# A change to a kernel

A Trainium2 kernel in raw Bass. Each change is traced through the code before it is run; then its result is given, and at the end why.

## The inputs

From the reference program:

~~~python
kernel_name = 'mk_gnn_ffn_d2_gnn_r32_cc86c4'
~~~

The reference program's inputs, by name, type and shape:

~~~text
x: float32 [256, 512]
src: int32 [4352]
dst: int32 [4352]
edge_attr_512: float32 [4352, 512]
L0_gnn_W: float32 [512, 512]
L0_gnn_b: float32 [512]
L0_gnn_diffusion_weights: float32 [4]
L0_ffn_Wr: float32 [512, 4]
L0_ffn_br: float32 [4]
L0_ffn_Wgate: float32 [4, 512, 4]
L0_ffn_bgate: float32 [4, 4]
L0_ffn_W1: float32 [16, 512, 64]
L0_ffn_W3: float32 [16, 512, 64]
L0_ffn_W2: float32 [16, 64, 512]
L1_gnn_path_coeffs: float32 [64]
L1_gnn_path_indices: int32 [64, 3]
L1_ffn_controller: float32 [512, 16, 4]
L1_ffn_f1: float32 [512, 16, 4, 32]
L1_ffn_f2: float32 [16, 4, 32, 512]
~~~

## The kernel

This version passes the check below. Parts that the changes do not touch are left out, as marked.

~~~python
import concourse.bass as bass
from concourse import mybir
from contextlib import ExitStack
def graph_and_experts(nc, x, src, dst, edge, gnn_w, gnn_b, diff_w, wr, br, wgate, bgate,
                      w1, w3, w2, coef, paths, ctrl, f1, f2, out):
    F32, BF16, I32 = mybir.dt.float32, mybir.dt.bfloat16, mybir.dt.int32
    ALU, ACT, AX = mybir.AluOpType, mybir.ActivationFunctionType, mybir.AxisListType
    P = 128
    N, D = x.shape
    H = N // P
    KC = D // P
    E = src.shape[0]
    T = E // P
    NP = coef.shape[0]
    U = 32
    NS = D // U
    G = wr.shape[1]
    EX = wgate.shape[1]
    HC = w2.shape[0] // P
    STEPS = diff_w.shape[0] - 1
    TG = 16
    NG = N // TG
    ES = ctrl.shape[1]
    FC = f2.shape[0] // P
    EQ = ES // FC
    FE = P // EQ
    PH = P // TG
    ROWQ = 4
    RQ = P // ROWQ
    EQX = EX // ROWQ
    QF = FC // EQ
    GR = 32 // TG
    NR = P // 32
    BLOCKS = [10, 14, 10]
    FIRST = [0, 10, 24]
    KEPT = [8, 6, 4]
    PT = 4
    PE_TILES = 8
    PT2 = [k - PT for k in KEPT]
    ROW_PATHS = -(-NP // 3)
    COL_PATHS = -(-NP // 6)
    assert NS ** 6 <= 2 ** 24
    LEAD, REST_LEAD = 6, 11
    NB = len(BLOCKS)
    QT = -(-PE_TILES // 4)
    BMAX = max(BLOCKS)
    LATE = FIRST[2]
    SLOTS = 12
    OWN_SLOTS, XN_SLOTS, PART_SLOTS = 5, 2, 3
    DR = 5
    BEHIND = 14
    DIRECT = [0, 2, 0]
    SUMS_LEAD = 8
    FREE_SLOTS = 2
    SPLIT = 7
    KEPT_AT = BLOCKS[2] - KEPT[2] - (BLOCKS[2] - SPLIT)
    SPLIT_ROWS = 2
    OH_A, OH_B = 7, 9
    STEP_W = N + 2
    assert sum(BLOCKS) == T and STEPS == 3
    with ExitStack() as ctx:
        def sb(name, shape, dt=F32):
            return ctx.enter_context(nc.sbuf_tensor(name, shape, dt))
        def sem(name):
            return ctx.enter_context(nc.semaphore(name))
        psum = ctx.enter_context(nc.psum_tensor("psum", [P, 8 * 512], F32))
        bank = [psum[:, i * 512:(i + 1) * 512] for i in range(8)]
        def product_sums(room, n, k):
            b = room.bitcast(mybir.dt.uint8).rearrange("p (s e) -> p s e", e=4 * n)
            return b[:, bass.ds(k, 1), :].rearrange("p o e -> p (o e)").bitcast(F32)
        def path_sums(k):
            return product_sums(psum[:, 4 * 512:], PT * U, k)
        def more_sums(b, k):
            return product_sums(psum[:, 0:NS * PT2[b] * U], PT2[b] * U, k)
        def carve(base, dt_size=4):
# ... lines 76 to 92 left out
            return take
        xs = sb("xs", [P, H, D])
        xn = sb("xn", [P, H, D])
        edges = sb("edges", [P, T, D])
        src_t = sb("src_t", [P, H, PE_TILES * P], BF16)
        xn_rows = nc.dram_tensor("xn_rows", [N, D], F32, kind="Internal").ap()
        big = sb("big", [P, (2 * BLOCKS[0] + BLOCKS[1] + BLOCKS[1] - KEPT[1]) * D + T * STEP_W // 2 + 2 * T + 3 * NP])
        prod = sb("prod", [P, OWN_SLOTS, BMAX, U])
        dst_oh = sb("dst_oh", [P, DR, N])
        xparts = sb("xparts", [P, 3, H, D], BF16)
        ident = sb("ident", [P, P])
        iota_w = sb("iota_w", [P, STEP_W], BF16)
        iota_b = iota_w[:, 0:N]
        node_id = sb("node_id", [P, H])
        zero_b = sb("zero_b", [P, P], BF16)
        tie = sb("tie", [P, P])
        take = carve(sb("row_room", [P, EQ + P // EQ + 2 * PH + GR + 2 * P])[:])
        set_of, row_sets, row_group, group_of, pair_of, set_wide, group_wide = (
            take([n]) for n in (EQ, P // EQ, PH, PH, GR, P, P))
        select = sb("select", [P, QF * P], BF16)[:]
        coef_b = sb("coef_b", [P, NP])
        path_w = sb("path_w", [1, ROW_PATHS + 2 * COL_PATHS], I32)
        idx_f = sb("idx_f", [P, 3, T])
        stats = sb("stats", [P, H, 6])
        mv = sb("mv", [P, H, 2])
        rstd = sb("rstd", [P, H])
        shift = sb("shift", [P, 1])
        root = sb("root", [P, H + 1])
        rinv = sb("rinv", [P, H, 1])
        rinv2 = sb("rinv2", [P, H, 1])
        eps = sb("eps", [P, 1])
        small = prod[:].rearrange("p s t u -> p (s t u)")
        def extra_slots(room, n):
            return room[:, 0:n * BMAX * U].rearrange("p (s t u) -> p s t u", s=n, u=U)
        slots = [prod[:, i] for i in range(OWN_SLOTS - FREE_SLOTS, OWN_SLOTS)]
        slots += [extra_slots(xn[:].rearrange("p h d -> p (h d)"), XN_SLOTS)[:, i] for i in range(XN_SLOTS)]
        slots += [prod[:, i] for i in range(OWN_SLOTS - FREE_SLOTS)]
        for room, n in ((xparts[:].rearrange("p k h d -> p (k h d)").bitcast(F32), PART_SLOTS),
                        (src_t[:].rearrange("p h n -> p (h n)").bitcast(F32), SLOTS - OWN_SLOTS - XN_SLOTS - PART_SLOTS)):
            slots += [extra_slots(room, n)[:, i] for i in range(n)]
        def slot(n):
            return slots[n % SLOTS]
        def direct(b, p):
            return p < DIRECT[b]
# ... lines 137 to 158 left out
        def edges_of(b):
            lo = FIRST[b] if b < NB - 1 else 0
            return edges[:, lo:lo + BLOCKS[b], :]
# ... lines 162 to 170 left out
        rsum = take([H, 1])
# ... lines 172 to 210 left out
        def load_words(engine, lo, n):
            regs = [engine.alloc_register(f"{engine.engine.name}_word{load_words.made + i}") for i in range(n)]
            load_words.made += n
            engine.load(regs, path_w[0:1, lo:lo + n])
            return [engine.snap(r, donate=True, min_val=0, max_val=NS ** 6 - 1) for r in regs]
        load_words.made = 0
        def moved(engine, value, top):
            reg = engine.alloc_register(f"{engine.engine.name}_moved{load_words.made}")
            load_words.made += 1
            engine.reg_mov(reg, value)
            return engine.snap(reg, donate=True, min_val=0, max_val=top)
        def move_word(engine, words, i):
            words[i] = moved(engine, words[i], NS ** 6 - 1)
        def column(word, field):
            v = word
            if field:
                v = v // NS ** field
            if field < 5:
                v = v % NS
            return nc.s_assert_within(v, 0, NS - 1,
                                      skip_runtime_bounds_check_because="segment numbers are below the segments")
        def segment(ap, seg):
            b = ap.bitcast(mybir.dt.uint8).rearrange("p t (s u) -> p t s u", u=4 * U)
            return b[:, :, bass.ds(seg, 1), :].rearrange("p t o u -> p t (o u)").bitcast(mybir.dt.float32)
        def first_column(words, p):
            return column(words[p % ROW_PATHS], 2 * (p // ROW_PATHS))
        def out_column(words, p):
            return column(words[p % ROW_PATHS], 2 * (p // ROW_PATHS) + 1)
        def single_column(words, p):
            return column(words[p // 6], p % 6)
        def scatter_order(b):
            tiles = [FIRST[b] + i % BLOCKS[b] for i in range(KEPT[b], KEPT[b] + BLOCKS[b])]
            return [(FIRST[b] + i, t) for i, t in enumerate(tiles)]
        def tile_sums(b, t):
            i = t - FIRST[b]
            return kept_sums[b][:, i, :] if i < KEPT[b] else rest_sums[b][:, i - KEPT[b], :]
        def scatter_paths(b):
            n = BLOCKS[b - 1] if b else 0
            return [1 + i * (NP - 4) // n for i in range(n)]
        scatter_tile = {n: t for b in range(NB) for n, t in scatter_order(b)}
        split_tiles = [t for _, t in scatter_order(NB - 1)][BLOCKS[NB - 1] - SPLIT:]
        def gather_bank(t):
            return bank[(0, 1, 2, 4, 5, 6, 7, 3)[t % 8]]
        def sum_banks(b):
            return [4, 5, 6, 7] + list(range(PT2[b]))
        def banks_before(b):
            return sum(len(sum_banks(i)) for i in range(b))
        def rows_bank(q, h):
            return bank[(6, 7, 0, 1, 2, 3, 4, 5)[H * q + h]]
        def y_rows(i):
            k, r = divmod(i, NR)
            return yT[:, 2 * k:2 * k + 2].rearrange("p k c (h r n) -> p h (k c) r n", h=H, r=NR)[:, :, :, r, :]
        def f1_sb(kc):
            return f1_parts[kc // 2][:, kc % 2, :]
        def f2_sb(c):
            return f2_lo[:, c, :] if c < 6 else f2_hi[:, c - 6, :]
        x_in, idx_in, w_in, w1_in, w3_in, w2_in = (sem(n) for n in
                                                   ("x_in", "idx_in", "w_in", "w1_in", "w3_in", "w2_in"))
        edge_in = [sem(f"edge_in{b}") for b in range(NB)]
        ctrl_in, f1_in, f2_in, f2b_in, small_in, stored = (sem(n) for n in ("ctrl_in", "f1_in", "f2_in", "f2b_in", "small_in", "stored"))
        bias_in, path_in, packed = sem("bias_in"), sem("path_in"), sem("packed")
        made = sem("made")
        const = sem("const")
        chain = sem("chain")
        var_ready, root_ready = sem("var_ready"), sem("root_ready")
        xn_ready, xn_act, centred = sem("xn_ready"), sem("xn_act"), sem("centred")
        xnT_ps, xnT_a, xnT_v = sem("xnT_ps"), sem("xnT_a"), sem("xnT_v")
        idx_ready, onehot = sem("idx_ready"), sem("onehot")
        steps_v, steps_a, dst_hot = sem("steps_v"), sem("steps_a"), sem("dst_hot")
        shift_v, shift_a = sem("shift_v"), sem("shift_a")
        h_ps, h_ready = sem("h_ps"), sem("h_ready")
        bc_ps, bc_copied, src_made = sem("bc_ps"), sem("bc_copied"), sem("src_made")
        cnt_ps, link_ready, sym_ps, adj_ready = (sem(n) for n in ("cnt_ps", "link_ready", "sym_ps", "adj_ready"))
        cmat_ready, s2_ps, s3_ps, series_ready, series2_ready = (
            sem(n) for n in ("cmat_ready", "s2_ps", "s3_ps", "series_ready", "series2_ready"))
        diff_ps, inv_ready, rows_scaled = sem("diff_ps"), sem("inv_ready"), sem("rows_scaled")
        logit_ps, route_in, exp_done, tw_ready, twT_ps, twT_ready = (
            sem(n) for n in ("logit_ps", "route_in", "exp_done", "tw_ready", "twT_ps", "twT_ready"))
# ... lines 289 to 310 left out
        def by_vector(t):
            return t % 3 == 2
        def halves(ap):
            return ap.rearrange("(h p) f -> p h f", p=P)
        def rows(ap):
            return ap.rearrange("(c p) n -> p c n", p=P)
        edge_v = edge.rearrange("(p t) f -> p t f", p=P)
        @block.sync
        def _(sp):
            sp.dma_start(idx_i[:, 0], src.rearrange("(p t) -> p t", p=P)).then_inc(idx_in, 16)
            sp.dma_start(idx_i[:, 1], dst.rearrange("(p t) -> p t", p=P)).then_inc(idx_in, 16)
            sp.dma_start(xs[:], halves(x)).then_inc(x_in, 16)
            sp.dma_start(w_sb, rows(gnn_w)).then_inc(w_in, 16)
            sp.dma_start(bias_b, gnn_b.rearrange("(o n) -> o n", o=1).broadcast_to([P, D])).then_inc(bias_in, 16)
            sp.dma_start(dw_b, diff_w.rearrange("(o n) -> o n", o=1).broadcast_to([P, STEPS + 1])).then_inc(bias_in, 16)
            sp.dma_start(route_bias[:, 0:G], br.rearrange("(o n) -> o n", o=1).broadcast_to([P, G])).then_inc(small_in, 16)
            sp.dma_start(route_bias[:, G:], bgate.rearrange("(o n) -> o n", o=1).broadcast_to([P, EX])).then_inc(small_in, 16)
            sp.dma_start(w_cat[:, :, 0:G], rows(wr)).then_inc(small_in, 16)
            sp.dma_start(w_cat[:, :, G:], rows(wgate)).then_inc(small_in, 16)
            sp.dma_start(coef_b[:], coef.rearrange("(o n) -> o n", o=1).broadcast_to([P, NP])).then_inc(small_in, 16)
            sp.dma_start(path_i, paths.rearrange("(o n) k -> o n k", o=1)).then_inc(path_in, 16)
            sp.dma_start(w1_sb, rows(w1)).then_inc(w1_in, 16)
            sp.dma_start(w3_sb, rows(w3)).then_inc(w3_in, 16)
            sp.dma_start(w2_sb, rows(w2)).then_inc(w2_in, 16)
            for b in range(NB - 1):
                sp.dma_start(edges_of(b), edge_v[:, FIRST[b]:FIRST[b] + BLOCKS[b], :]).then_inc(edge_in[b], 16)
            for h in range(H):
                sp.wait_ge(xn_ready, H + h + 2)
                sp.dma_start(xn_rows[h * P:(h + 1) * P, :], xn[:, h, :]).then_inc(xn_out, 16)
            for i in range(BLOCKS[2] // 2):
                sp.wait_ge(mults, NP + 6 * i)
                sp.dma_start(edges_of(2)[:, 2 * i:2 * i + 2, :], edge_v[:, LATE + 2 * i:LATE + 2 * i + 2, :])\
                    .then_inc(edge_in[NB - 1], 16)
            sp.wait_ge(mults, NP * (NB - 1))
            sp.dma_start(ctrl_sb, rows(ctrl)).then_inc(ctrl_in, 16)
            w = f1.shape[1] // 2
            for i in range(2 * KC):
                sp.wait_ge(mults, NP * (NB - 1) + 4 + 5 * i)
                sp.dma_start(f1_sb(i // 2)[:, i % 2 * w:(i % 2 + 1) * w], rows(f1)[:, i // 2, i % 2 * w:(i % 2 + 1) * w])\
                    .then_inc(f1_in, 16)
            for i in range(0, 6, 2):
                sp.wait_ge(mults, NP * (NB - 1) + 44 + 3 * i)
                sp.dma_start(f2_lo[:, i:i + 2, :], rows(f2)[:, i:i + 2, :]).then_inc(f2_in, 16)
            sp.wait_ge(mults, NP * NB)
            sp.dma_start(f2_hi, rows(f2)[:, 6:FC, :]).then_inc(f2b_in, 16)
            for i, (h, lo, hi) in enumerate(((0, 0, D), (1, 0, D // 2), (1, D // 2, D))):
                sp.wait_ge(fin, i + 1)
                sp.dma_start(halves(out)[:, h, lo:hi], xs[:, h, lo:hi]).then_inc(stored, 16)
            sp.wait_ge(stored, 16 * 3)
        @block.gpsimd
        def _(pool):
            def eye_of(ap, base, made_at):
                pool.wait_ge(made, made_at)
                return nc.gpsimd.affine_select(out=ap, in_=ap, compare_op=ALU.not_equal, fill=1.0, base=base,
                                               pattern=[[-1, ap.shape[-1]]], channel_multiplier=1)
            nc.gpsimd.memset(ident[:], 0.0).then_inc(made, 1)
            nc.gpsimd.memset(ident_b, 0.0).then_inc(made, 1)
            nc.gpsimd.memset(eye, 0.0).then_inc(made, 1)
            nc.gpsimd.memset(zero_b[:], 0.0).then_inc(const, 1)
            nc.gpsimd.iota(iota_w[:], pattern=[[1, STEP_W]], base=0, channel_multiplier=0,
                           allow_small_or_imprecise_dtypes=True).then_inc(const, 1)
            nc.gpsimd.iota(node_id[:], pattern=[[P, H]], base=0, channel_multiplier=1,
                           allow_small_or_imprecise_dtypes=True).then_inc(const, 1)
            nc.gpsimd.memset(eps[:], 1e-5).then_inc(const, 1)
            eye_of(ident[:], 0, 1).then_inc(const, 1)
            eye_of(ident_b, 0, 2).then_inc(const, 1)
            for h in range(H):
                eye_of(eye[:, h, :], P * h, 3).then_inc(const, 1)
            pool.wait_ge(xn_act, 1)
            pool.wait_ge(xn_ready, H + 1)
            nc.gpsimd.memset(spread, 0.0).then_inc(made, 1)
            for j in range(ROWQ):
                pool.wait_ge(made, 4 + j)
                nc.gpsimd.affine_select(out=spread, in_=spread, compare_op=ALU.not_equal, fill=1.0, base=-j * (RQ + EQX),
                                        pattern=[[-1, EQX], [0, HC * P // EX]], channel_multiplier=1)\
                    .then_inc(sel_ready if j == ROWQ - 1 else made, 1)
            def gather_rows(b):
                if b == 0:
                    pool.wait_ge(xn_out, 16 * H)
                for i in range(0 if b else PE_TILES, BLOCKS[b]):
                    n = FIRST[b] + i - FIRST[1]
                    if n >= 4:
                        pool.wait_ge(mults, 3 * (n - 3))
                    nc.gpsimd.indirect_dma_start(
                        out=rows_of[b][:, i, :], out_offset=None, in_=xn_rows,
                        in_offset=bass.IndirectOffsetOnAxis(ap=idx_i[:, 0, FIRST[b] + i:FIRST[b] + i + 1], axis=0))\
                        .then_inc(row_in[b], 16)
            pool.wait_ge(cnt_ps, 1)
            nc.gpsimd.memset(rest_sums[0], 0.0).then_inc(cleared[0], 1)
            nc.gpsimd.memset(rest_sums[1][:, 4:, :], 0.0).then_inc(cleared[1], 1)
            pool.wait_ge(hid, HC // 2)
            nc.gpsimd.memset(select, 0.0).then_inc(made, 1)
            nc.gpsimd.iota(tie[:].rearrange("p (g t) -> p g t", t=TG), pattern=[[0, PH], [1, TG]], base=0,
                           channel_multiplier=0, allow_small_or_imprecise_dtypes=True).then_inc(sel_ready, 1)
            se_v = select.rearrange("k (c g e) -> k c g e", g=PH, e=EQ)
            for h in range(H):
                pool.wait_ge(made, 8 + h)
                nc.gpsimd.affine_select(out=se_v, in_=se_v, compare_op=ALU.not_equal, fill=1.0, base=-ES * h,
                                        pattern=[[-EQ, FC], [0, PH], [-1, EQ]], channel_multiplier=1)\
                    .then_inc(sel_ready if h else made, 1)
            gather_rows(0)
            gather_rows(1)
            gather_rows(2)
        @block.scalar
        def _(act):
            def root_of_variance(n, h):
                act.wait_ge(var_ready, H * n + h + 1)
                scale = rinv2[:, h, :] if n == 1 else 1.0
                nc.scalar.activation(root[:, h:h + 1], mv[:, h, 1:2], ACT.Sqrt, bias=eps[:], scale=scale).then_inc(root_ready, 1)
            def normalise_first(n, of):
                act.wait_ge(centred, n)
                nc.scalar.activation(xn[:, 0, :], of[:, 0, :], ACT.Identity, bias=shift[:], scale=rstd[:, 0:1]).then_inc(xn_act, 1)
            def copy_xnT(stage, to, h):
                act.wait_ge(xnT_ps, (0, 2, 5)[stage] + h + 1)
                chunks = KC if stage == 0 or h == 0 else KC // 2
                nc.scalar.activation(to[:, 0:chunks, h * P:(h + 1) * P],
                                     bank[h][:, 0:chunks * P].rearrange("p (c n) -> p c n", n=P), ACT.Copy).then_inc(xnT_a, 1)
            act.wait_ge(const, 4)
            def copy_broadcast(lo, hi):
                for q in range(lo, hi):
                    n = min(4, PE_TILES - 4 * q) * P
                    act.wait_ge(bc_ps, q + 1)
                    nc.scalar.activation(src_bc[:, q * 512:q * 512 + n], bank[6 + q % 2][:, 0:n], ACT.Copy)\
                        .then_inc(bc_copied, 1)
            nc.scalar.activation(root[:, H:H + 1], eps[:], ACT.Sqrt)
            scalar_tiles = [t for t in range(T) if not by_vector(t)]
            def make_steps(lo, hi):
                for t in scalar_tiles[lo:hi]:
                    nc.scalar.activation(steps[:, t, :], iota_w[:], ACT.Sign, bias=idx_f[:, 2, t:t + 1], scale=-1.0)\
                        .then_inc(steps_a, 1)
            act.wait_ge(idx_ready, 3)
            make_steps(0, 8)
            for h in range(H):
                root_of_variance(0, h)
            copy_broadcast(0, 2)
            make_steps(8, 12)
            for h in range(H):
                copy_xnT(0, xnT, h)
            make_steps(12, T)
            copy_broadcast(2, QT)
            act.wait_ge(cnt_ps, 1)
            nc.scalar.activation(shifted[:, 0, :], bank[4][:, 1:N + 1], ACT.Copy).then_inc(shift_a, 1)
            act.wait_ge(inv_ready, 1)
            for h in range(H):
                nc.scalar.activation(xs[:, h, :], xs[:, h, :], ACT.Copy, scale=rsum[:, h, :]).then_inc(rows_scaled, 1)
            root_of_variance(1, 0)
            normalise_first(1, xs)
            root_of_variance(1, 1)
            for h in range(H):
                copy_xnT(1, xnT, h)
            act.wait_ge(route_in, 1)
            nc.scalar.activation(small[:, 0:40], small[:, 0:40], ACT.Exp).then_inc(exp_done, 1)
            for c in range(HC):
                act.wait_ge(up_ps, c + 1)
                if c >= 2:
                    act.wait_ge(hid, c - 1)
                nc.scalar.activation(gate[c % 2], bank[2 + c % 4][:, 0:N], ACT.Silu).then_inc(gated, 1)
            act.wait_ge(packed, 3)
            words = load_words(act, ROW_PATHS, COL_PATHS)
            act.wait_ge(dst_hot, T)
            for n in range(DR):
                nc.scalar.activation(dst_oh[:, n, :], dst_ohb[:, scatter_tile[n], :], ACT.Copy).then_inc(dst_made, 1)
            nc.scalar.activation(root[:, H:H + 1], eps[:], ACT.Sqrt)
            for h in range(H):
                root_of_variance(2, h)
                act.wait_ge(xn_ready, H + h + 2)
                nc.scalar.activation(xparts[:, 0, h, :], xn[:, h, :], ACT.Copy).then_inc(part_a, 1)
                act.wait_ge(part_r, 2 * h + 1)
                nc.scalar.activation(xparts[:, 1, h, :], rest[:, h, :], ACT.Copy).then_inc(part_a, 1)
            def copy_gathered(t):
                act.wait_ge(gat_ps, t + 1)
                nc.scalar.activation(x1g[0][:, t, :], gather_bank(t), ACT.Copy).then_inc(gathered, 1)
            def one_hot(n):
                act.wait_ge(scattered, n - DR + 1)
                nc.scalar.activation(dst_oh[:, n % DR, :], dst_ohb[:, scatter_tile[n], :], ACT.Copy).then_inc(dst_made, 1)
            def scattered_at(n):
                b = max(i for i in range(NB) if FIRST[i] <= n)
                return NP * (b + 1) + scatter_paths(b + 1)[n - FIRST[b]]
            def scale(n):
                b, p = n // NP, n % NP
                if p == DIRECT[b]:
                    act.wait_ge(edge_in[b], 16 if b < NB - 1 else 16 * (BLOCKS[b] // 2))
                if b and (p % 6 == 0 or p == DIRECT[b]):
                    move_word(act, words, p // 6)
# ... lines 495 to 503 left out
                nc.scalar.activation(slot(n)[:, 0:BLOCKS[b], :],
                                     segment(edges_of(b), single_column(words, p)),
                                     ACT.Copy, scale=coef_b[:, p:p + 1]).then_inc(scaled, 1)
            def copy_sums(b, lo, hi):
                if b >= 2:
# ... lines 509 to 525 left out
            for n in range(FREE_SLOTS + XN_SLOTS, NP * NB):
# ... lines 527 to 537 left out
                if not direct(b, p):
                    scale(n)
                if b == 2 and p == LEAD - 1:
                    copy_sums(1, 0, PT)
# ... lines 542 to 555 left out
                    act.wait_ge(left_done, i)
                    nc.scalar.activation(sum_parts[:, i - 1, 1, :], tile_sums(NB - 1, split_tiles[i - 1]), ACT.Copy)\
                        .then_inc(mid_done, 1)
                    if i < KEPT_AT:
                        copy_sums(NB - 1, (i - 1) * kept_banks // (KEPT_AT - 1), i * kept_banks // (KEPT_AT - 1))
            def keep_x3(h):
                if h:
                    act.wait_ge(xn_ready, 2 * H + 2)
                nc.scalar.activation(xs[:, h, :], bank[2 + h], ACT.Copy).then_inc(x3_ready, 1)
            root_of_variance(3, 0)
            normalise_first(2, psum[:, 2 * 512:4 * 512].rearrange("p (h d) -> p h d", h=H))
            root_of_variance(3, 1)
            for h in range(H):
                copy_xnT(2, xnT2, h)
            for h in range(H):
                keep_x3(h)
            act.wait_ge(row_masks, 3)
            act.wait_ge(pt_ps, GR)
            nc.scalar.activation(perm_r[:, :, :, 1, :].rearrange("p h c e -> p (h c) e"),
                                 bank[6][:, 0:P].rearrange("p (c e) -> p c e", e=EQ), ACT.Copy, scale=pair_of[:, 1:2])\
                .then_inc(bd_ready_a, 1)
            for i in range(0, H * NR, 2):
                act.wait_ge(y_ps, i + 1)
                nc.scalar.activation(y_rows(i), bank[i].rearrange("p (h a n) -> p h a n", h=H, n=GR * EQ), ACT.Copy).then_inc(y_even, 1)
            def keep_hidden(k):
                act.wait_ge(hidT_ps, k + 1)
                nc.scalar.activation(hid_bd[:, 8 * k:8 * k + 8, :].rearrange("p c n -> p (c n)"), bank[4 + k], ACT.Copy)\
                    .then_inc(bd_made, 1)
            keep_hidden(0)
            def row_high(q, h):
                act.wait_ge(rows_ps, H * q + h + 1)
                nc.scalar.activation(row_parts[:, q, h, 0, :], rows_bank(q, h), ACT.Copy).then_inc(rows_hi, 1)
            def row_middle(q, h):
                act.wait_ge(rows_left, H * q + h + 1)
                nc.scalar.activation(row_parts[:, q, h, 1, :], row_left[:, q, h, :], ACT.Copy).then_inc(rows_mid, 1)
            def keep_rows(q):
                act.wait_ge(rows_ps, H * q + 1)
                nc.scalar.activation(made_rows[:, q - SPLIT_ROWS, 0, :], rows_bank(q, 0), ACT.Copy).then_inc(rows_h0, 1)
# ... lines 594 to 598 left out
            row_middle(0, 1)
            row_high(1, 1)
            row_middle(1, 0)
            keep_rows(2)
            row_middle(1, 1)
            keep_rows(3)
        @block.vector
        def _(dve):
            links = [0]
            lns = [0]
            def link(ins):
                links[0] += 1
                ins.then_inc(chain, 1)
                dve.wait_ge(chain, links[0])
            def variance(h, of=xs[:]):
                link(nc.vector.bn_stats(out=stats[:, h, :], in_=of[:, h, :]))
                nc.vector.bn_aggr(out=mv[:, h, :], in_=stats[:, h, :]).then_inc(var_ready, 1)
            def inverse(h, by_rows):
                lns[0] += 1
                dve.wait_ge(root_ready, lns[0])
                link(nc.vector.reciprocal(rstd[:, h:h + 1], root[:, h:h + 1]))
                if by_rows:
                    link(nc.vector.tensor_tensor(rstd[:, h:h + 1], rstd[:, h:h + 1], rinv[:, h, :], ALU.mult))
            def normalise(h, of=xs[:], by_rows=False):
                inverse(h, by_rows)
                nc.vector.tensor_scalar(xn[:, h, :], of[:, h, :], mv[:, h, 0:1], rstd[:, h:h + 1],
                                        ALU.subtract, ALU.mult).then_inc(xn_ready, 1)
            def centre(by_rows=False):
                inverse(0, by_rows)
                nc.vector.scalar_tensor_tensor(out=shift[:], in0=mv[:, 0, 0:1], scalar=-1.0, in1=rstd[:, 0:1],
                                               op0=ALU.mult, op1=ALU.mult).then_inc(centred, 1)
            def copy_xnT(stage, to):
                dve.wait_ge(xnT_ps, (0, 2, 5)[stage] + 3)
                nc.vector.tensor_copy(to[:, KC // 2:, P:2 * P], bank[7][:, 0:KC // 2 * P].rearrange("p (c n) -> p c n", n=P))\
                    .then_inc(xnT_v, 1)
            def one_hots(lo, hi):
                for t in range(lo, hi):
                    nc.vector.tensor_scalar(src_oh[:, t, :], iota_b, idx_f[:, 0, t:t + 1], None, ALU.is_equal)\
                        .then_inc(onehot, 1)
                    if by_vector(t):
                        nc.vector.tensor_scalar(steps[:, t, :], iota_w[:], idx_f[:, 2, t:t + 1], None, ALU.is_le)\
                            .then_inc(steps_v, 1)
            def dst_one_hots(lo, hi):
                for t in range(lo, hi):
                    nc.vector.tensor_scalar(dst_ohb[:, t, :], iota_b, idx_f[:, 1, t:t + 1], None, ALU.is_equal)\
                        .then_inc(dst_hot, 1)
            dve.wait_ge(idx_in, 32)
            nc.vector.tensor_copy(src_b, idx_i[:, 0]).then_inc(idx_ready, 1)
            nc.vector.tensor_scalar(idx_f[:, 2], idx_i[:, 1], 0.5, None, ALU.add).then_inc(idx_ready, 1)
            nc.vector.tensor_copy(idx_f[:, 0:2], idx_i).then_inc(idx_ready, 1)
            dve.wait_ge(idx_ready, 3)
# ... lines 650 to 655 left out
            for h in range(H):
                normalise(h)
            one_hots(OH_B, T)
            dve.wait_ge(cnt_ps, 1)
# ... lines 660 to 664 left out
            def src_one_hots(lo, hi):
                for q in range(lo, hi):
                    n = min(4, PE_TILES - 4 * q) * P
                    dve.wait_ge(bc_copied, q + 1)
                    for h in range(H):
                        nc.vector.tensor_scalar(src_t[:, h, q * 512:q * 512 + n], src_bc[:, q * 512:q * 512 + n],
                                                node_id[:, h:h + 1], None, ALU.is_equal).then_inc(src_made, 1)
# ... lines 672 to 674 left out
            dve.wait_ge(const, 4 + 2 + H)
            for h in range(H):
                last = nc.vector.scalar_tensor_tensor(out=adj[:, h, :], in0=bank[0][:, h * N:(h + 1) * N], scalar=0.5,
                                                      in1=eye[:, h, :], op0=ALU.is_gt, op1=ALU.add,
                                                      accum_out=rsum[:, h, :])
                last.then_inc(adj_ready, 1)
            dve.wait_ge(adj_ready, H)
            link(nc.vector.tensor_scalar(rsum, rsum, 1.0, None, ALU.max))
            link(nc.vector.reciprocal(rinv[:], rsum))
            nc.vector.tensor_tensor(rinv2[:], rinv[:], rinv[:], ALU.mult).then_inc(inv_ready, 1)
            for h in range(H):
                nc.vector.tensor_scalar(cmat[:, h, :], adj[:, h, :], rinv[:, h, :], None, ALU.mult).then_inc(cmat_ready, 1)
            link(nc.vector.tensor_scalar(series2, adj, dw_b[:, 2:3], None, ALU.mult))
            nc.vector.tensor_scalar(series, adj, dw_b[:, 1:2], None, ALU.mult).then_inc(chain, 1)
            nc.vector.tensor_scalar(w0sum, rsum, dw_b[:, 0:1], None, ALU.mult).then_inc(chain, 1)
            links[0] += 2
            dve.wait_ge(chain, links[0])
            for h in range(H):
                link(nc.vector.scalar_tensor_tensor(out=series[:, h, :], in0=eye[:, h, :], scalar=w0sum[:, h, :],
                                                    in1=series[:, h, :], op0=ALU.mult, op1=ALU.add))
            dve.wait_ge(s2_ps, 1)
            for h in range(H):
                nc.vector.scalar_tensor_tensor(out=series2[:, h, :], in0=bank[1][:, h * N:(h + 1) * N], scalar=dw_b[:, 3:4],
                                               in1=series2[:, h, :], op0=ALU.mult, op1=ALU.add).then_inc(series2_ready, 1)
            dve.wait_ge(h_ps, 1)
            nc.vector.tensor_tensor(cur[:, 0, :], bank[2], bias_b, ALU.add).then_inc(h_ready, 1)
            src_one_hots(1, QT)
            dve.wait_ge(s3_ps, 1)
            for h in range(H):
                nc.vector.tensor_tensor(series[:, h, :], series[:, h, :], bank[4][:, h * N:(h + 1) * N], ALU.add)\
                    .then_inc(series_ready, 1)
            dve.wait_ge(h_ps, 2)
            nc.vector.tensor_tensor(cur[:, 1, :], bank[3], bias_b, ALU.add).then_inc(h_ready, 1)
            for h in range(H):
                dve.wait_ge(rows_scaled, h + 1)
                dve.wait_ge(diff_ps, h + 1)
                link(nc.vector.scalar_tensor_tensor(out=xs[:, h, :], in0=bank[6 + h], scalar=0.0, in1=xs[:, h, :],
                                                    op0=ALU.max, op1=ALU.add))
                if h:
                    centre(True)
                variance(h)
            normalise(1, by_rows=True)
            copy_xnT(1, xnT)
            dve.wait_ge(small_in, 16 * 5)
            R = H * (1 + G)
            sm = [0]
            def room(n):
                v = small[:, sm[0]:sm[0] + n]
                sm[0] += n
                return v
            prob = room(R * G)
            p2 = prob.rearrange("p (r k) -> p r k", k=G)
            dve.wait_ge(logit_ps, 1)
            link(nc.vector.tensor_tensor(prob.rearrange("p (h k) -> p h k", h=H),
                                         bank[6][:, 0:R * G].rearrange("p (h k) -> p h k", h=H),
                                         route_bias.rearrange("p (o k) -> p o k", o=1).broadcast_to([P, H, G + EX]), ALU.add))
            mx = room(R).rearrange("p (r o) -> p r o", o=1)
            link(nc.vector.tensor_reduce(mx, p2, AX.X, ALU.max))
            nc.vector.tensor_tensor(p2, p2, mx.broadcast_to([P, R, G]), ALU.subtract).then_inc(route_in, 1)
            dve.wait_ge(exp_done, 1)
            link(nc.vector.tensor_reduce(mx, p2, AX.X, ALU.add))
            link(nc.vector.reciprocal(mx, mx))
            link(nc.vector.tensor_tensor(p2, p2, mx.broadcast_to([P, R, G]), ALU.mult))
            def pairs():
                return room(R * G * G).rearrange("p (r i j) -> p r i j", i=G, j=G)
            gt, eq = pairs(), pairs()
            low = room(G * G).rearrange("p (i j) -> p i j", j=G)
            for i in range(G):
                for j in range(G):
                    last = nc.vector.memset(low[:, i, j:j + 1], 1.0 if j < i else 0.0)
            link(last)
            pj = p2.rearrange("p r (o k) -> p r o k", o=1).broadcast_to([P, R, G, G])
# ... lines 747 to 771 left out
            for h in range(H):
                nc.vector.scalar_tensor_tensor(
                    out=tw[:, h], in0=fh[:, h, 0, :].rearrange("p (k o) -> p k o", o=1).broadcast_to([P, G, G]),
                    scalar=float(G) ** -0.5, in1=fh[:, h, 1:, :], op0=ALU.mult, op1=ALU.mult).then_inc(tw_ready, 1)
            def pack_paths():
                def part(lo, n):
                    return path_w[:, lo:lo + n].rearrange("o (n k) -> o n k", k=1)
                dve.wait_ge(path_in, 16)
                for field in range(1, 6):
                    for at, count, every in ((0, ROW_PATHS, 2), (ROW_PATHS, COL_PATHS, 1), (ROW_PATHS + COL_PATHS, COL_PATHS, 1)):
# ... lines 782 to 788 left out
                        last = nc.vector.scalar_tensor_tensor(
                            out=part(at, n), in0=path_i[:, more.start:more.stop:more.step, k:k + 1], scalar=float(NS ** field),
                            in1=part(at, n) if field > 1 else path_i[:, first.start:first.stop:first.step, k0:k0 + 1],
                            op0=ALU.mult, op1=ALU.add)
                        last.then_inc(packed if field == 5 else chain, 1)
                    if field < 5:
                        links[0] += 3
                        dve.wait_ge(chain, links[0])
            def hidden(c):
                dve.wait_ge(gated, c + 1)
                nc.vector.tensor_tensor(hT[:, c, :], gate[c % 2], bank[2 + c % 4][:, N:2 * N], ALU.mult).then_inc(hid, 1)
            for c in range(HC):
                if c == 2:
# ... lines 802 to 809 left out
                for j in {5: (0, 1, 2), 7: (3,)}.get(c, ()):
                    dve.wait_ge(tw_ps, j + 1)
                    dve.wait_ge(hid, 2 * j + 2)
                    v = hT[:, 2 * j:2 * j + 2, :].rearrange("p c n -> p (c n)")
                    nc.vector.tensor_tensor(v, v, bank[(0, 1, 6, 7)[j]], ALU.mult).then_inc(hid_w, 1)
            def fold(to, of, k):
                return nc.vector.tensor_reduce(to.rearrange("p (e o) -> p e o", o=1), of.rearrange("p (a e) -> p e a", e=k), AX.X,
                                               ALU.add)
            def count_runs(to, of, k):
                return nc.vector.tensor_reduce(to.rearrange("p (e o) -> p e o", o=1), of.rearrange("p (e a) -> p e a", e=k), AX.X,
                                               ALU.add)
# ... lines 821 to 829 left out
            for h in range(H):
                dve.wait_ge(down_ps, h + 1)
                nc.vector.scalar_tensor_tensor(out=xs[:, h, :], in0=xs[:, h, :], scalar=rinv[:, h, :], in1=bank[2 + h],
                                               op0=ALU.mult, op1=ALU.add).then_inc(x2_ready, 1)
                dve.wait_ge(x2_ready, h + 1)
                variance(h)
# ... lines 836 to 851 left out
            def multiply(n):
# ... lines 853 to 867 left out
                if direct(b, p):
# ... lines 869 to 871 left out
                    nc.vector.scalar_tensor_tensor(
                        out=v, in0=segment(xg[:, 0:tiles, :], first_column(words[b], p)), scalar=coef_b[:, p:p + 1],
                        in1=segment(edges_of(b), i2), op0=ALU.mult, op1=ALU.mult).then_inc(mults, 1)
                    return
                dve.wait_ge(scaled, sum(not direct(*divmod(m, NP)) for m in range(n + 1)))
                nc.vector.tensor_tensor(v, segment(xg[:, 0:tiles, :], first_column(words[b], p)), v, ALU.mult).then_inc(mults, 1)
            def add(n):
                b, p = divmod(n, NP)
                if p == 0:
                    dve.wait_ge(mults, n + 1)
                    dve.wait_ge(cleared[b], (1, 2, BLOCKS[b] - KEPT[b])[b])
                if n:
                    dve.wait_ge(sums, n)
                v = segment(rest_sums[b], out_column(words[b], p))
                nc.vector.tensor_tensor(v, v, slot(n)[:, KEPT[b]:BLOCKS[b], :], ALU.add).then_inc(sums, 1)
            multiply(0)
            for n in range(NP * NB):
# ... lines 889 to 927 left out
            for h in range(H):
                dve.wait_ge(pf_ps, h + 1)
                for to, lo, n in ((back_b, 0, SPLIT_ROWS), (back, SPLIT_ROWS, QF - SPLIT_ROWS)):
                    nc.vector.tensor_tensor(
                        to[:, h], bank[h][:, lo * P:(lo + n) * P].rearrange("p (a n) -> p a n", n=P),
                        group_wide.rearrange("p (a n) -> p a n", a=1).broadcast_to([P, n, P]), ALU.mult).then_inc(back_ready, 1)
            for k in range(2):
                dve.wait_ge(in_ps, k + 1)
                nc.vector.scalar_tensor_tensor(
                    out=hid_x[:, k], in0=bank[2 + k].rearrange("p (a n) -> p a n", n=P), scalar=0.0,
                    in1=set_wide.rearrange("p (a n) -> p a n", a=1).broadcast_to([P, EQ, P]),
                    op0=ALU.max, op1=ALU.mult).then_inc(hid_made, 1)
            def row_rest(q, h):
                dve.wait_ge(rows_hi, H * q + h + 1)
                nc.vector.tensor_tensor(row_left[:, q, h, :], rows_bank(q, h), row_parts[:, q, h, 0, :], ALU.subtract)\
                    .then_inc(rows_left, 1)
            def row_low(q, h):
                dve.wait_ge(rows_mid, H * q + h + 1)
                nc.vector.tensor_tensor(row_parts[:, q, h, 2, :], row_left[:, q, h, :], row_parts[:, q, h, 1, :], ALU.subtract)\
                    .then_inc(rows_lo, 1)
            def keep_rows(q):
                dve.wait_ge(rows_ps, H * q + 2)
                nc.vector.tensor_copy(made_rows[:, q - SPLIT_ROWS, 1, :], rows_bank(q, 1)).then_inc(rows_h1, 1)
# ... lines 951 to 960 left out
            for i, (h, lo, hi) in enumerate(((0, 0, D), (1, 0, D // 2), (1, D // 2, D))):
                dve.wait_ge(res_ps, i + 1)
                v = xs[:, h, lo:hi]
                nc.vector.tensor_tensor(v, v, bank[6 + h if lo == 0 else 0][:, 0:hi - lo], ALU.add).then_inc(fin, 1)
        @block.tensor
        def _(pe):
            mm = nc.tensor.matmul
            def keep_warm(to, n):
                for _ in range(n):
                    mm(to[:, 0:N], zero_b[:], iota_b, start=True, stop=True)
# ... lines 971 to 984 left out
            def wait_xnT(stage, h, kc):
                if kc == 0:
                    pe.wait_ge(xnT_a, H * stage + h + 1)
                if stage and h and kc == KC // 2:
                    pe.wait_ge(xnT_v, stage)
# ... lines 990 to 993 left out
            def broadcast(q):
                if q >= 2:
                    pe.wait_ge(bc_copied, q - 1)
                for t in range(4 * q, min(4 * q + 4, PE_TILES)):
                    last = mm(bank[6 + q % 2][:, (t % 4) * P:(t % 4 + 1) * P], src_b[:, t:t + 1].broadcast_to([P, P]),
                              ident_b, start=True, stop=True)
                last.then_inc(bc_ps, 1)
            def count(lo, hi):
                for t in range(lo, hi):
                    pe.wait_ge(onehot, t + 1)
                    if by_vector(t):
                        pe.wait_ge(steps_v, sum(by_vector(i) for i in range(t + 1)))
                    else:
                        pe.wait_ge(steps_a, sum(not by_vector(i) for i in range(t + 1)))
                    for h in range(H):
                        last = mm(bank[4 + h][:, 0:STEP_W], src_oh[:, t, h * P:(h + 1) * P], steps[:, t, :],
                                  start=t == 0, stop=t == T - 1)
                if hi == T:
                    last.then_inc(cnt_ps, 1)
# ... lines 1013 to 1018 left out
            def project(h, lo, hi):
                for kc in range(lo, hi):
                    last = mm(bank[2 + h], xnT[:, kc, h * P:(h + 1) * P], w_sb[:, kc, :], start=kc == 0, stop=kc == KC - 1)
                if hi == KC:
                    last.then_inc(h_ps, 1)
            def square(to, left, right, done, ready):
                for h in range(H):
                    for c in range(H):
                        pe.wait_ge(ready, c + 1)
                        last = mm(to[:, h * N:(h + 1) * N], left[:, c, h * P:(h + 1) * P], right[:, c, :],
                                  start=c == 0, stop=c == H - 1)
                last.then_inc(done, 1)
# ... lines 1031 to 1097 left out
            def gather_part(t, h, k):
                last = mm(gather_bank(t), src_t[:, h, t * P:(t + 1) * P], xparts[:, k, h, :],
                          start=h == 0 and k == 0, stop=h == H - 1 and k == 2)
                if h == H - 1 and k == 2:
                    last.then_inc(gat_ps, 1)
            def scatter(b, n, t):
                if n == FIRST[b]:
                    pe.wait_ge(sums, NP * (b + 1))
                if t == FIRST[b] or n == 0:
                    pe.wait_ge(block_out, banks_before(b + 1))
                if n == 0:
                    for h in range(H):
                        mm(bank[2 + h], ident[:], xs[:, h, :], start=True, stop=False)
                pe.wait_ge(dst_made, n + 1)
                for h in range(H):
                    last = mm(bank[2 + h], dst_oh[:, n % DR, h * P:(h + 1) * P], tile_sums(b, t), start=False, stop=False)
                last.then_inc(scattered, 1)
            def scatter_split(i, h):
                pe.wait_ge(lo_done, i + 1)
                for k in range(3):
                    last = mm(bank[2 + h], dst_ohb[:, split_tiles[i], h * P:(h + 1) * P], sum_parts[:, i, k, :],
                              start=False, stop=i == SPLIT - 1 and k == 2)
                if i == SPLIT - 1:
                    last.then_inc(half_done, 1)
# ... lines 1122 to 1217 left out
            def transpose_hidden(k):
                pe.wait_ge(hid_made, k + 1)
                for i in range(EQ):
                    last = nc.tensor.transpose(bank[4 + k][:, i * P:(i + 1) * P], hid_x[:, k, i, :], ident[:])
                last.then_inc(hidT_ps, 1)
            def hidden_in(k, i, lo, hi):
                for kc in range(lo, hi):
                    for j in range(2):
                        c = 8 * k + 2 * i + j
                        last = mm(bank[2 + k][64 * j:64 * j + 64, i * P:(i + 1) * P], yT[:, kc, c, :],
                                  f1_sb(kc)[:, c * P:(c + 1) * P], start=k > 0 and kc == 0, stop=k > 0 and kc == KC - 1, skip_group_check=True)
                return last
# ... lines 1230 to 1233 left out
            for i in range(EQ):
                hidden_in(0, i, KC // 2, KC)
            mm(bank[2], zero_b[:], select, start=False, stop=True).then_inc(in_ps, 1)
            for i in range(EQ):
                if i == EQ // 2:
# ... lines 1239 to 1264 left out
def kernel(**inputs):
# ... lines 1266 to 1269 left out
    E, D, HID = a["L0_ffn_W1"].shape
# ... lines 1271 to 1281 left out
    args = [nc.dram_tensor(f"in_{k}", v.shape, mybir.dt.from_np(v.dtype), kind="ExternalInput").ap()
            for k, v in arrays.items()]
    out = nc.dram_tensor("out", a["x"].shape, mybir.dt.float32, kind="ExternalOutput").ap()
# ... lines 1285 to 1288 left out
~~~

## The check

Each version is built for the chip and then run in the instruction-level simulator with its race detector on. The run must end, and the outputs must be finite and agree with the reference within bounds. A version can fail by a data race, a semaphore race, a deadlock, NaN or inf, wrong values, a read of memory that it has not written, or a refusal by the build. The simulator fills memory that was never written with NaN and refuses most reads of bytes that still belong to an earlier tile.

## Change 1, to the kernel above

~~~diff
--- before.py
+++ after.py
@@ -119,7 +119,7 @@
         shift = sb("shift", [P, 1])
         root = sb("root", [P, H + 1])
         rinv = sb("rinv", [P, H, 1])
-        rinv2 = sb("rinv2", [P, H, 1])
+        eps_rows = sb("eps_rows", [P, H, 1])
         eps = sb("eps", [P, 1])
         small = prod[:].rearrange("p s t u -> p (s t u)")
         def extra_slots(room, n):
@@ -415,8 +415,8 @@
         def _(act):
             def root_of_variance(n, h):
                 act.wait_ge(var_ready, H * n + h + 1)
-                scale = rinv2[:, h, :] if n == 1 else 1.0
-                nc.scalar.activation(root[:, h:h + 1], mv[:, h, 1:2], ACT.Sqrt, bias=eps[:], scale=scale).then_inc(root_ready, 1)
+                bias = eps_rows[:, h, :] if n == 1 else eps[:]
+                nc.scalar.activation(root[:, h:h + 1], mv[:, h, 1:2], ACT.Sqrt, bias=bias).then_inc(root_ready, 1)
             def normalise_first(n, of):
                 act.wait_ge(centred, n)
                 nc.scalar.activation(xn[:, 0, :], of[:, 0, :], ACT.Identity, bias=shift[:], scale=rstd[:, 0:1]).then_inc(xn_act, 1)
@@ -450,7 +450,7 @@
             copy_broadcast(2, QT)
             act.wait_ge(cnt_ps, 1)
             nc.scalar.activation(shifted[:, 0, :], bank[4][:, 1:N + 1], ACT.Copy).then_inc(shift_a, 1)
-            act.wait_ge(inv_ready, 1)
+            act.wait_ge(inv_ready, H)
             for h in range(H):
                 nc.scalar.activation(xs[:, h, :], xs[:, h, :], ACT.Copy, scale=rsum[:, h, :]).then_inc(rows_scaled, 1)
             root_of_variance(1, 0)
@@ -613,18 +613,16 @@
             def variance(h, of=xs[:]):
                 link(nc.vector.bn_stats(out=stats[:, h, :], in_=of[:, h, :]))
                 nc.vector.bn_aggr(out=mv[:, h, :], in_=stats[:, h, :]).then_inc(var_ready, 1)
-            def inverse(h, by_rows):
+            def inverse(h):
                 lns[0] += 1
                 dve.wait_ge(root_ready, lns[0])
                 link(nc.vector.reciprocal(rstd[:, h:h + 1], root[:, h:h + 1]))
-                if by_rows:
-                    link(nc.vector.tensor_tensor(rstd[:, h:h + 1], rstd[:, h:h + 1], rinv[:, h, :], ALU.mult))
-            def normalise(h, of=xs[:], by_rows=False):
-                inverse(h, by_rows)
+            def normalise(h, of=xs[:]):
+                inverse(h)
                 nc.vector.tensor_scalar(xn[:, h, :], of[:, h, :], mv[:, h, 0:1], rstd[:, h:h + 1],
                                         ALU.subtract, ALU.mult).then_inc(xn_ready, 1)
-            def centre(by_rows=False):
-                inverse(0, by_rows)
+            def centre():
+                inverse(0)
                 nc.vector.scalar_tensor_tensor(out=shift[:], in0=mv[:, 0, 0:1], scalar=-1.0, in1=rstd[:, 0:1],
                                                op0=ALU.mult, op1=ALU.mult).then_inc(centred, 1)
             def copy_xnT(stage, to):
@@ -681,7 +679,6 @@
             dve.wait_ge(adj_ready, H)
             link(nc.vector.tensor_scalar(rsum, rsum, 1.0, None, ALU.max))
             link(nc.vector.reciprocal(rinv[:], rsum))
-            nc.vector.tensor_tensor(rinv2[:], rinv[:], rinv[:], ALU.mult).then_inc(inv_ready, 1)
             for h in range(H):
                 nc.vector.tensor_scalar(cmat[:, h, :], adj[:, h, :], rinv[:, h, :], None, ALU.mult).then_inc(cmat_ready, 1)
             link(nc.vector.tensor_scalar(series2, adj, dw_b[:, 2:3], None, ALU.mult))
@@ -692,6 +689,9 @@
             for h in range(H):
                 link(nc.vector.scalar_tensor_tensor(out=series[:, h, :], in0=eye[:, h, :], scalar=w0sum[:, h, :],
                                                     in1=series[:, h, :], op0=ALU.mult, op1=ALU.add))
+            for h in range(H):
+                nc.vector.scalar_tensor_tensor(out=eps_rows[:, h, :], in0=rsum[:, h, :], scalar=1e-5, in1=rsum[:, h, :],
+                                               op0=ALU.mult, op1=ALU.mult).then_inc(inv_ready, 1)
             dve.wait_ge(s2_ps, 1)
             for h in range(H):
                 nc.vector.scalar_tensor_tensor(out=series2[:, h, :], in0=bank[1][:, h * N:(h + 1) * N], scalar=dw_b[:, 3:4],
@@ -711,9 +711,9 @@
                 link(nc.vector.scalar_tensor_tensor(out=xs[:, h, :], in0=bank[6 + h], scalar=0.0, in1=xs[:, h, :],
                                                     op0=ALU.max, op1=ALU.add))
                 if h:
-                    centre(True)
+                    centre()
                 variance(h)
-            normalise(1, by_rows=True)
+            normalise(1)
             copy_xnT(1, xnT)
             dve.wait_ge(small_in, 16 * 5)
             R = H * (1 + G)
~~~

### Trace

1. Hunks in order.
 - `rinv2` becomes `eps_rows`, both `[P, H, 1]` fp32.
 - `root_of_variance`: for `n == 1` the per-row operand moves from `scale` to `bias`, and the scale becomes the default.
 - ACT's wait on `inv_ready` goes from 1 to H.
 - `inverse`, `normalise` and `centre` lose `by_rows`, and with it a linked multiply of `rstd` by `rinv`.
 - The `rinv2` multiply, which carried the only printed `inv_ready` increment, goes.
 - Two new `scalar_tensor_tensor` on VectorE write `eps_rows`, each incrementing `inv_ready`, placed after the `series` links and before `dve.wait_ge(s2_ps, 1)`.
 - The calls `centre(True)` and `normalise(1, by_rows=True)` become plain.

2. Sizes. `bank[0][:, h * N:(h + 1) * N]` and the 512-column banks go with N = 256, so H = 2. `eps_rows` takes the same bytes per partition as `rinv2` did, so the space total is unchanged.

3. Does the arithmetic agree? ACT scales `xs` by `rsum` and VectorE adds `max(bank[6 + h], 0)`, so stage 1 normalises rows that are r = `rsum` times the true rows. Let V be the variance of the stored rows. Before: root = sqrt(V/r² + 1e-5), then rstd = (1/root)·(1/r) = 1/sqrt(V + 1e-5·r²). After: the new instruction gives (r · 1e-5) · r = 1e-5·r², root = sqrt(V + 1e-5·r²), rstd = 1/root. The two are algebraically equal. The Trainium skill's page on ScalarE activation LUTs gives an ACTIVATE as func(scale · in + bias), so moving the factor into the bias does what this algebra needs.

4. Is the range safe? `adj` has entries up to 2, from `is_gt` plus `eye`, so r is at most about 257, and at least 1 by `tensor_scalar(rsum, rsum, 1.0, None, ALU.max)`. The bias then lies between 1e-5 and about 0.66. The square root's argument is positive, so neither NaN nor inf arises there. The mean in `mv` is subtracted in stored units and multiplied by an rstd in inverse stored units, as before. The later `scalar=rinv[:, h, :]` rescale of `xs` is untouched. Only rounding differs, a few units in the last place.

5. Who writes `eps_rows` before ACT reads it? VectorE writes h = 0, `inv_ready` to 1; then h = 1, `inv_ready` to 2. ACT has `act.wait_ge(inv_ready, H)`, which is 2, ahead of the `rows_scaled` loop and hence ahead of `root_of_variance(1, 0)`. The total of printed increments is 2, so only both together meet the wait. It could not be met early by one instruction twice. Both columns are written in full across 128 partitions.

6. Does the `rsum` read by the new instructions see final values? `link(nc.vector.tensor_scalar(rsum, rsum, 1.0, None, ALU.max))` increments `chain` on completion and VectorE waits for it. The new instructions come well after that wait. ACT's own reads, `scale=rsum[:, h, :]`, now follow two increments by instructions issued after that wait, so the ordering for ACT is kept, although the increment's carrier changed.

7. Could a later writer of `rsum`'s room overtake the new reads? `carve` and `take` are partly left out, so overlaps there cannot be read off. ACT still reads `rsum` after `inv_ready` is 2, that is, after both new reads have completed. Any writer ordered after ACT's reads is therefore ordered after these too.

8. Does the later increment close a cycle? ACT stops at `inv_ready` until VectorE has gone past the series links. Before them VectorE waits on `cnt_ps`, `adj_ready`, `const`, `bc_copied`, and `chain`. ACT's contributions are `shift_a` and `bc_copied`: QT = 2, and `copy_broadcast(0, 2)` and the shift copy precede the ACT wait. Between the old increment and the new one the printed VectorE code waits only on `chain`, its own semaphore. The `s2_ps` wait comes after the new instructions. Thus ACT is released by VectorE alone from there, and `rows_scaled` still follows. No cycle appears in the printed lines.

9. Do the `chain` counts hold with the removed links? `link` increments `links[0]` and waits on that number together, so dropping the linked `rstd` multiply drops one increment and one count each time. The manual pair still has `links[0] += 2` beside two `chain` increments. The new instructions touch only `inv_ready`. In `pack_paths`, partly left out, counting is relative to `links[0]`, which shifts consistently.

10. What covered `rstd` once the multiply went? `link(nc.vector.reciprocal(rstd[:, h:h + 1], root[:, h:h + 1]))` waits for its own completion before `normalise` or `centre` reads it. The Trainium skill's VectorE page warns that DRAIN does not make a same-engine read-after-write safe; here the link's wait supplies the semaphore. ACT's `normalise_first(1, xs)` reads `rstd[:, 0:1]` after `centred`, which follows that link.

11. `lns` and `root_ready`: one count per `inverse` still, with one `root_ready` per `root_of_variance`. ACT for n = 1, h = 0 waits `var_ready` 3; VectorE's h = 0 `variance` gives it before `centre()` at h = 1. The sequence is unaltered.

12. `rinv` neighbours: `link(nc.vector.reciprocal(rinv[:], rsum))` waits on completion, so the `cmat` instructions, now immediately after, read finished values.

13. Are the operands legal? `eps_rows[:, h, :]` is `[P, 1]` fp32 in SBUF, the pointer form a bias takes. In the new VectorE instruction both inputs are `rsum[:, h, :]`, starting at the same partition, so the different-quadrant hang does not arise; the output has one element per partition, the same as each input.

14. Stale names: no printed line still uses `rinv2` or `by_rows`. Other callers of `normalise` may sit in lines left out; those are not guessed at.

15. Weighing: the algebra agrees, the producers are counted, and no wait goes unmet. The riskiest new access is ACT's read of `eps_rows` as bias in `root_of_variance(1, h)`, closed by `act.wait_ge(inv_ready, H)`. The remaining risk is rounding flipping a discrete routing choice, which is slight. The forecast is a pass.

Verdict before the run: it passes the check (chance of passing: 94 in 100).

### Result

The version passed the check. It also gave the right result on a Trainium2 chip.

## Why change 1 passed

A near version produced NaN or inf:

~~~text
NonfiniteError: stats has 256 nonfinite elements, 33.33333333333333%
~~~

From that version to this one (the hunks that bear on the fault; 11 others are left out):

~~~diff
--- before.py
+++ after.py
@@ -412,4 +414,8 @@
         @block.scalar
         def _(act):
+            def root_of_variance(n, h):
+                act.wait_ge(var_ready, H * n + h + 1)
+                bias = eps_rows[:, h, :] if n == 1 else eps[:]
+                nc.scalar.activation(root[:, h:h + 1], mv[:, h, 1:2], ACT.Sqrt, bias=bias).then_inc(root_ready, 1)
             def normalise_first(n, of):
                 act.wait_ge(centred, n)
@@ -597,14 +613,15 @@
             def variance(h, of=xs[:]):
                 link(nc.vector.bn_stats(out=stats[:, h, :], in_=of[:, h, :]))
-                link(nc.vector.bn_aggr(out=mv[:, h, :], in_=stats[:, h, :]))
-            def inverse(h, by_rows):
-                link(nc.vector.tensor_scalar(rstd[:, h:h + 1], mv[:, h, 1:2], 1e-5, -0.5,
-                                             ALU.add, ALU.mult))
-            def normalise(h, of=xs[:], by_rows=False):
-                inverse(h, by_rows)
+                nc.vector.bn_aggr(out=mv[:, h, :], in_=stats[:, h, :]).then_inc(var_ready, 1)
+            def inverse(h):
+                lns[0] += 1
+                dve.wait_ge(root_ready, lns[0])
+                link(nc.vector.reciprocal(rstd[:, h:h + 1], root[:, h:h + 1]))
+            def normalise(h, of=xs[:]):
+                inverse(h)
                 nc.vector.tensor_scalar(xn[:, h, :], of[:, h, :], mv[:, h, 0:1], rstd[:, h:h + 1],
                                         ALU.subtract, ALU.mult).then_inc(xn_ready, 1)
-            def centre(by_rows=False):
-                inverse(0, by_rows)
+            def centre():
+                inverse(0)
                 nc.vector.scalar_tensor_tensor(out=shift[:], in0=mv[:, 0, 0:1], scalar=-1.0, in1=rstd[:, 0:1],
                                                op0=ALU.mult, op1=ALU.mult).then_inc(centred, 1)
~~~

The easiest break was the unit of the stored rows. ACT scales `xs` by `rsum`, so with r for a row's `rsum` the stage-1 variance V is r² times the true one. The old code undid this with a scale and a second multiply of `rstd`; this version leaves V alone and raises epsilon to 1e-5·r² in `eps_rows`. Algebraically 1/sqrt(V + 1e-5·r²) equals the old rstd; that follows from the code and from the ScalarE page's func(scale·in + bias). `act.wait_ge(inv_ready, H)` keeps ACT from reading `eps_rows` before both columns are written, and the linked `reciprocal` finishes `rstd` before its use.

The near version shows what the square root and reciprocal prevent. Its `inverse` computed `rstd` as (variance + 1e-5)·(-0.5), with `ALU.add, ALU.mult`: no root and no inverse, so the row size was amplified roughly as its cube instead of being normalised. The message blames `stats`: 256 elements at a third means 768 were examined, the size of one `[P, 6]` write of `bn_stats`, with two bad per partition on average. Likely these are squared-deviation sums that overflowed in a later normalisation; the message names no stage. Here `ACT.Sqrt` and `reciprocal(rstd[:, h:h + 1], root[:, h:h + 1])` keep the rows near unit size.

The trace in hindsight. Step 3 decided it, with step 5 for order. Step 8 is false in part: "Before them VectorE waits on `cnt_ps`, `adj_ready`, `const`, `bc_copied`, and `chain`" and "ACT's contributions are `shift_a` and `bc_copied`" omit `root_ready`, which `normalise(h)` awaits; the first also omits `idx_in` and `idx_ready`, and the second omits `steps_a`, which reaches VectorE through `cnt_ps` and which ACT finishes before its `inv_ready` wait. `root_of_variance(0, h)` gives it before ACT's `inv_ready` wait, so no cycle follows. The printed `bc_copied` wait, in `src_one_hots(1, QT)`, comes after the new instructions; an earlier one, like any VectorE wait on `shift_a`, would rest on left-out lines. Step 4's "a few units in the last place" was a guess. Steps 7 and 14 left unseen lines open. The passing run and the right result on the chip settle the routing doubt for the test's inputs.

To carry over. When a normalisation's row scale is folded into its epsilon, check that epsilon carries the square of the scale and that the reader's wait counts every column's write; also check that the chain still takes a root and an inverse.
